# A change to a kernel

A Trainium2 kernel in raw Bass. Each change is traced through the code before it is run; then its result is given, and at the end why.

## The inputs

The reference program's inputs, by name, type and shape:

~~~text
L0_attn_x: float32 [2, 1024, 256]
L0_attn_W_key: float32 [64, 256]
L0_attn_W_value: float32 [64, 256]
L0_attn_W_output: float32 [256, 64]
L0_attn_W_shift: float32 [256, 256]
L0_attn_gate: float32 [256]
L0_attn_time_decay: float32 [64]
L0_attn_time_first: float32 [64]
L0_attn_ln_gamma: float32 [256]
L0_attn_ln_beta: float32 [256]
L0_ffn_W0: float32 [1024, 256]
L0_ffn_bias0: float32 [1024]
L0_ffn_W1: float32 [256, 1024]
L0_ffn_bias1: float32 [256]
L1_attn_Wq: float32 [256, 256]
L1_attn_bq: float32 [256]
L1_attn_Wk: float32 [256, 256]
L1_attn_bk: float32 [256]
L1_attn_Wv: float32 [256, 256]
L1_attn_bv: float32 [256]
L1_attn_Wo: float32 [256, 256]
L1_attn_bo: float32 [256]
L1_ffn_gate_w: float32 [8, 256]
L1_ffn_expert_fc1: float32 [8, 176, 256]
L1_ffn_expert_fc2: float32 [8, 176, 256]
L1_ffn_expert_proj: float32 [8, 256, 176]
L1_ffn_shared_fc1: float32 [704, 256]
L1_ffn_shared_fc2: float32 [704, 256]
L1_ffn_shared_proj: float32 [256, 704]
L1_ffn_shared_gate_w: float32 [1, 256]
~~~

## The kernel

This version passes the check below. Parts that the changes do not touch are left out, as marked.

~~~python
from contextlib import ExitStack
import math
import numpy as np
import concourse.bass as bass
from concourse import mybir
F32, F16 = mybir.dt.float32, mybir.dt.float16
ALU, ACT, AX = mybir.AluOpType, mybir.ActivationFunctionType, mybir.AxisListType
P = 128
B, T, D = 2, 1024, 256
KD = D // P
GT = 4
GW = GT * P
NG = B * T // GW
FF = 1024
FC = FF // P
NST = 64
NE, FE, FS = 8, 176, 704
FM = NE * FE + FS
MC = -(-FM // P)
ML = FM - (MC - 1) * P
NR = NE + 1
# ... lines 22 to 32 stand in the diff
WS = 2.0 ** 8
US = 2.0 ** 4
CS = 2.0 ** 8
SEL = US / (WS * CS)
# ... lines 37 to 45 left out
O_PR = O_F2 + KD * FM
O_AQ = O_PR + MC * D
O_AK = O_AQ + KD * D
O_AV = O_AK + KD * D
O_AO = O_AV + KD * D
# ... lines 51 to 57 stand in the diff
S_B0, S_LW, S_U, S_BQ, S_BK = 0, FC, FC + 1, FC + 2, FC + 4
SCOLS = FC + 6
R_B1, R_G, R_GAM, R_BET, R_BV, R_BO = range(6)
def block_kernel(nc, x_in, w_in, small_in, rows_in, ident_in, sel_in, order_in, masks_in, alibi_in, out):
    ctx = ExitStack()
    with ctx:
        def sb(name, shape, dt):
            return ctx.enter_context(nc.sbuf_tensor(name, shape, dt))
        def sem(name):
            return ctx.enter_context(nc.semaphore(name))
        shared = sb("shared", [P, SHARED // 4], F32)
        def part_of_shared():
            at = [0]
            def part(name, shape, dt):
# ... lines 72 to 74 left out
                assert at[0] <= SHARED, (name, at[0])
# ... lines 76 to 82 left out
        wkv_part, moe_part, att_part = part_of_shared(), part_of_shared(), part_of_shared()
# ... lines 84 to 91 left out
        ve = sb("ve", [P, GT], F32)
        rstd = sb("rstd", [P, GT], F32)
# ... lines 94 to 98 left out
        small = sb("small", [P, SCOLS], F32)
        rows = sb("rows", [P, 6, D], F32)
        ident = sb("ident", [P, P], F16)
# ... lines 102 to 104 left out
        hT = sb("hT", [P, FC, GW], F16)
# ... lines 106 to 129 left out
        zh = wkv_part("zh", [P, GT, D], F16)
        zl = wkv_part("zl", [P, GT, D], F16)
        zTh = wkv_part("zTh", [P, KD, GW], F16)
        zTl = wkv_part("zTl", [P, KD, GW], F16)
        ka = wkv_part("ka", [NST, GW], F32)
        ev = wkv_part("ev", [NST, GW], F32)
        zve = sb("zve", [P, GT], F32)
        zrstd = sb("zrstd", [P, GT], F32)
        kb = wkv_part("kb", [NST, GW], F32)
        wkv = wkv_part("wkv", [NST, GW], F32)
        decay = sb("decay", [NST, 1], F32)
        decayw = wkv_part("decayw", [NST, GW], F32)
        nu = sb("nu", [NST, 1], F32)
# ... lines 143 to 163 stand in the diff
        low_banks = [ctx.enter_context(nc.psum_tensor(f"bank{i}", [P, 512], F32)) for i in range(2)]
        mid = ctx.enter_context(nc.psum_tensor("mid", [P, 4, 512], F32))
        bank = [low_banks[0][:], low_banks[1][:]] + [mid[:, i, :] for i in range(4)]
        ybank = ctx.enter_context(nc.psum_tensor("ybank", [P, 2, 512], F32))
        tp = bank[0].bitcast(F16).rearrange("p (k c) -> p k c", k=KD)
        order4 = order[:].unsqueeze(1).to_broadcast([P, GT, NE])
        tp2 = bank[1].bitcast(F16).rearrange("p (k c) -> p k c", k=KD)
# ... lines 171 to 177 left out
        x_done = sem("x_done")
# ... lines 179 to 181 left out
        ve_done = sem("ve_done")
        rstd_done = sem("rstd_done")
# ... lines 184 to 238 left out
        p32_done = sem("p32_done")
        ph_done = sem("ph_done")
        pl_done = sem("pl_done")
# ... lines 242 to 251 stand in the diff
        mt_ready = sem("mt_ready")
        mT_done = sem("mT_done")
        st_ready = sem("st_ready")
        exp_done = sem("exp_done")
        pv_done = sem("pv_done")
# ... lines 257 to 259 left out
        att_done = sem("att_done")
        ah_done = sem("ah_done")
        al_done = sem("al_done")
        ath_ready = sem("ath_ready")
        atl_ready = sem("atl_ready")
# ... lines 265 to 273 stand in the diff
        def tiles(g, t=0, n=GT):
            return bass.ds(g * GT + t, n)
        def W(parts, col, n, rows_=P):
            return parts[0:rows_, col:col + n]
        def row(i, n):
            return rows[:, i:i + 1, :].to_broadcast([P, n, D])
        def pe_transpose_high(pe, n):
            pe.wait_ge(nh_done, n + 1)
            for t in range(GT):
                for k in range(KD):
                    last = nc.tensor.transpose(tp[:, k, t * P:(t + 1) * P], nh[:, t, k * P:(k + 1) * P], ident[:])
            last.then_inc(th_ready, 1)
        def pe_transpose_low(pe, n, ns):
            pe.wait_ge(nl_done, ns + 1)
            pe.wait_ge(xTh_done, n + 1)
            for t in range(GT):
                for k in range(KD):
                    last = nc.tensor.transpose(tp[:, k, t * P:(t + 1) * P], nl[:, t, k * P:(k + 1) * P], ident[:])
# ... lines 292 to 306 left out
        def pe_ffn(pe, n, f, g, steps):
# ... lines 308 to 315 left out
            def project(c):
                pe.wait_ge(gelu_done, FC * f + c + 1)
                if c == 0:
                    pe.wait_ge(x_done, n + 1)
# ... lines 320 to 336 left out
        def pe_moe(pe, n, ns, m, g, steps):
# ... lines 338 to 351 left out
            def project(c):
                rows_ = P if c < MC - 1 else ML
                pe.wait_ge(ul_done, MC * m + c + 1)
                if c == 0:
                    pe.wait_ge(x_done, n + 1)
# ... lines 357 to 375 left out
        def pe_wkv(pe, n, ns, q, b):
            pe.wait_ge(xTh_done, n + 2)
            pe.wait_ge(xTl_done, ns + 2)
            for j in range(2):
                if j == 0:
                    pe.wait_ge(x_done, n + 1)
# ... lines 382 to 410 left out
            for j in range(2):
                pe.wait_ge(stl_done, q + j + 1)
                if j == 1:
                    pe.wait_ge(x_done, n + 2)
# ... lines 415 to 420 left out
        def act_round(act, n):
# ... lines 422 to 424 left out
            nc.scalar.copy(nh[:], n32[:]).then_inc(nh_done, 1)
        def act_high_out(act, n, g):
            act.wait_ge(th_ready, n + 1)
            nc.scalar.copy(xTh[:, :, tokens(g)], tp).then_inc(xTh_done, 1)
# ... lines 429 to 431 left out
        def act_routes_out(act, m):
            act.wait_ge(ct_ready, m + 1)
            nc.scalar.copy(cT[:], tp[0:2 * NR, 0, :]).then_inc(cT_done, 1)
        def act_weights(act, r):
            for j in range(RING):
                act.wait_ge(w_in_done[j], 16 * (r + 1))
                nc.scalar.activation(wh[:, bass.ds((RING * r + j) * WCH, WCH)], stage[:, j, :], ACT.Copy,
                                     scale=WS).then_inc(w_high, 1)
        def act_ffn(act, f, steps):
            for c in range(FC):
                act.wait_ge(h_ready, FC * f + c + 1)
                nc.scalar.activation(hT[:, c, :], bank[2 + c % 4], ACT.Gelu, bias=small[:, S_B0 + c:S_B0 + c + 1],
                                     scale=1 / WS).then_inc(gelu_done, 1)
                for step in steps.get(c, ()):
                    step(act)
        def act_moe(act, m, steps):
            for c in range(MC):
                rows_ = P if c < MC - 1 else ML
                act.wait_ge(h1_ready, MC * m + c + 1)
                nc.scalar.activation(sg[0:rows_, c % 2, :], bank[2 + c % 2][0:rows_, :], ACT.Silu,
                                     scale=1 / WS).then_inc(silu_done, 1)
                act.wait_ge(u32_done, MC * m + c + 1)
                nc.scalar.copy(uh[0:rows_, c % 2, :], u32[0:rows_, c % 2, :]).then_inc(uh_done, 1)
                for step in steps.get(c, ()):
                    step(act)
        def act_wkv(act, q):
            for j in range(2):
# ... lines 459 to 461 left out
                nc.scalar.copy(zh[:], zn[:]).then_inc(zh_done, 1)
# ... lines 463 to 465 left out
                nc.scalar.copy(zTh[:], tp2).then_inc(zTh_done, 1)
            for j in range(2):
                act.wait_ge(kv_ready, q + j + 1)
                nc.scalar.activation(ka[:], bank[2 + j][0:NST, :], ACT.Exp, scale=-1 / WS).then_inc(ek_done, 1)
# ... lines 470 to 472 left out
                nc.scalar.copy(sth[:, j, :], st32[:, j, :]).then_inc(sth_done, 1)
# ... lines 474 to 476 left out
        def dve_moments(dve, n, g, first=False):
            dve.wait_ge(x_done, 1 if first else n - 2)
# ... lines 479 to 482 left out
            dve.sem_inc(wait_carrier, 1)
# ... lines 484 to 487 left out
            nc.vector.tensor_scalar(ve[:], mv[:, :, 1], EPS, None, ALU.add).then_inc(ve_done, 1)
        def dve_scale(dve, n, g):
            dve.wait_ge(rstd_done, n + 1)
# ... lines 491 to 504 left out
        def dve_skip(dve, n, j):
            dve.wait_ge(n32_done, n + 1)
            nc.vector.tensor_tensor(R[:, j, :, :], n32[:], omg[:].unsqueeze(1).to_broadcast([P, GT, D]),
                                    ALU.mult).then_inc(R_done, 1)
        def dve_routes(dve, m):
# ... lines 510 to 539 left out
            nc.vector.tensor_tensor(s1[:], s1[:], s2[:], ALU.add).then_inc(rt_sel, 1)
            nc.vector.tensor_scalar(comb[:, :, NE:NR], er[:, :, NE:NR], 1.0, None, ALU.add).then_inc(rt_sel, 1)
# ... lines 542 to 545 left out
            nc.vector.tensor_scalar(comb[:, :, NE:NR], er[:, :, NE:NR], CS, None, ALU.mult).then_inc(comb_done, 1)
# ... lines 547 to 558 left out
        def dve_ffn_sum(dve, n, f, g):
            dve.wait_ge(y_ready, n + 1)
            for h in range(2):
                nc.vector.scalar_tensor_tensor(t16[:, h, :].rearrange("p (t d) -> p t d", t=2),
                                               ybank[:, h, :].rearrange("p (t d) -> p t d", t=2), 1 / WS,
                                               row(R_B1, 2), ALU.mult, ALU.add).then_inc(t16_done, 1)
# ... lines 565 to 569 left out
            last.then_inc(x_done, 1)
        def dve_sum(dve, n, g, factor):
# ... lines 572 to 576 left out
            last.then_inc(x_done, 1)
        def dve_moe(dve, m, steps):
            for c in range(MC):
# ... lines 580 to 582 left out
                nc.vector.tensor_tensor(pr[0:rows_, c % 2, :], bank[4 + c % 2][0:rows_, :], sg[0:rows_, c % 2, :],
                                        ALU.mult).then_inc(pr_done, 1)
                dve.wait_ge(pr_done, MC * m + c + 1)
                nc.vector.tensor_tensor(u32[0:rows_, c % 2, :], bank[1][0:rows_, :], pr[0:rows_, c % 2, :],
                                        ALU.mult).then_inc(u32_done, 1)
                for step in steps.get(c, ()):
                    step(dve)
        def dve_wkv(dve, n, q, b):
            for j in range(2):
# ... lines 592 to 598 left out
                nc.vector.tensor_tensor(z[:], z[:], R[:, j, :, :], ALU.add).then_inc(wk_step, 1)
# ... lines 600 to 604 left out
                dve.sem_inc(wait_carrier, 1)
# ... lines 606 to 609 left out
                nc.vector.tensor_scalar(zve[:], mv[:, :, 1], EPS, None, ALU.add).then_inc(zve_done, 1)
# ... lines 611 to 630 left out
            for j in range(2):
                dve.wait_ge(ek_done, q + j + 1)
                nc.vector.tensor_scalar(kb[:], ka[:], 1.0, None, ALU.add).then_inc(wk2_step, 1)
# ... lines 634 to 636 left out
                nc.vector.scalar_tensor_tensor(wkv[:], bank[4 + j][0:NST, :], 1 / WS, ev[:], ALU.mult,
                                               ALU.mult).then_inc(wk2_step, 1)
                dve.wait_ge(wk2_step, 2 * (q + j) + 2)
                nc.vector.tensor_tensor_scan(st32[:, j, :], decayw[:], wkv[:],
                                             0.0 if j == 0 else st32[:, 0, GW - 1:GW], ALU.mult,
                                             ALU.add).then_inc(st_done, 1)
                dve.wait_ge(sth_done, q + j + 1)
                nc.vector.tensor_tensor(stl[:, j, :], st32[:, j, :], sth[:, j, :], ALU.subtract).then_inc(stl_done, 1)
            for j in range(2):
                dve_sum(dve, n + j, 2 * b + j, 1 / WS)
        def pool_root(pool, n, src, dst, src_done, dst_done):
            pool.wait_ge(src_done, n + 1)
            nc.gpsimd.tensor_tensor(dst[:], src[:], mhalf[:], ALU.pow).then_inc(dst_done, 1)
        def pool_moe(pool, m, steps):
            for c in range(MC):
                rows_ = P if c < MC - 1 else ML
                pool.wait_ge(uh_done, MC * m + c + 1)
                nc.gpsimd.tensor_tensor(ul[0:rows_, c % 2, :], u32[0:rows_, c % 2, :], uh[0:rows_, c % 2, :],
                                        ALU.subtract).then_inc(ul_done, 1)
                for step in steps.get(c, ()):
# ... lines 657 to 667 stand in the diff
        def pe_qkv(pe, n, ns, a, g):
            pe.wait_ge(xTh_done, n + 1)
            pe.wait_ge(xTl_done, ns + 1)
            for i, off in enumerate((O_AQ, O_AK)):
                for m in range(KD):
# ... lines 673 to 675 left out
                    for k in range(KD):
                        for j, (ws, xs) in enumerate(((wh, xTh), (wh, xTl), (wl, xTh))):
                            last = nc.tensor.matmul(bank[2 + o % 2], W(ws, off + k * D + m * P, P),
# ... lines 679 to 682 left out
            pe.wait_ge(v_done, a + 1)
            for t in range(GT):
                for j, (xs, ws) in enumerate(((xTh, wh), (xTh, wl), (xTl, wh))):
                    for k in range(KD):
                        last = nc.tensor.matmul(ybank[:, t // 2, (t % 2) * D:(t % 2 + 1) * D], xs[:, k, tokens(g, t, P)],
# ... lines 688 to 690 left out
        def act_qkv(act, a):
            for o in range(4):
                act.wait_ge(qk_ready, 4 * a + o + 1)
                act.wait_ge(pl_done, 4 * a + o + 1)
                q = o < 2
                m = o % 2
                nc.scalar.activation(p32[:, o % 2, :], bank[2 + o % 2], ACT.Identity,
# ... lines 698 to 779 stand in the diff
                                        skip_group_check=True)
            last.then_inc(st_ready, 1)
        def act_exp(act, u, s):
            c0 = span(s)
            act.wait_ge(pv_done, NS * u + s + 1)
            for j in range(QH):
                e = QH * s + j
                act.wait_ge(st_ready, QH * NS * u + e + 1)
                nc.scalar.activation(prob_t[:, s % 2, j, c0:512], bank[e % 2][:, c0:512], ACT.Exp,
                                     scale=1 / SS).then_inc(exp_done, 1)
        def pe_values(pe, u, par, s):
            qc, kt = STEPS[s]
            c0 = span(s)
# ... lines 793 to 799 stand in the diff
        def act_out(act, u, i):
            act.wait_ge(pv_done, NS * u + (HALF, NS)[i] + 2)
            nc.scalar.copy(o32, ybank[:, 0, :]).then_inc(o32_done, 1)
        def pe_out(pe, u, i):
            pe.wait_ge(o32_done, 2 * u + i + 1)
            for t in range(GT):
                last = nc.tensor.transpose(ybank[:, 1, t * P:(t + 1) * P], o32[:, t * P:(t + 1) * P], ident32[:])
            last.then_inc(ot_ready, 1)
        def dve_out(dve, u, i):
            dve.wait_ge(ot_ready, 2 * u + i + 1)
            ot = ybank[:, 1, :].rearrange("p (t j c) -> p t j c", t=GT, j=QH)
            nc.vector.reciprocal(rec[:], ot[:, :, :, DH]).then_inc(rec_done, 1)
            dve.wait_ge(rec_done, 2 * u + i + 1)
            dst = att[:, bass.ds(u * TT + (QC - 1 - i) * GT, GT), :].rearrange("p t (j c) -> p t j c", j=QH)
# ... lines 814 to 855 stand in the diff
            for t in range(GT):
                for k in range(KD):
                    last = nc.tensor.transpose(tp[:, k, t * P:(t + 1) * P], nh[:, t, k * P:(k + 1) * P], ident[:])
# ... lines 859 to 861 left out
            for t in range(GT):
                for k in range(KD):
                    last = nc.tensor.transpose(tp[:, k, t * P:(t + 1) * P], nl[:, t, k * P:(k + 1) * P], ident[:])
            last.then_inc(atl_ready, 1)
            pe.wait_ge(aTl_done, a + 1)
            pe.wait_ge(x_done, n + 1)
            for t in range(GT):
                for j, (xs, ws) in enumerate(((xTh, wh), (xTh, wl), (xTl, wh))):
                    for k in range(KD):
                        last = nc.tensor.matmul(ybank[:, t // 2, (t % 2) * D:(t % 2 + 1) * D], xs[:, k, tokens(g, t, P)],
# ... lines 872 to 874 left out
        def att_rows(b, j):
            return att[:, bass.ds(b * (H // QH) * TT, H // QH * TT), :].rearrange(
                "p (q t) c -> p t q c", t=TT)[:, j * GT:(j + 1) * GT, :, :]
        def quads(v):
# ... lines 879 to 885 stand in the diff
            act.wait_ge(ath_ready, a + 1)
            nc.scalar.copy(xTh[:, :, tokens(2 * b + j)], tp).then_inc(aTh_done, 1)
        def dve_att_project(dve, n, a, b, j):
# ... lines 889 to 893 left out
            for h in range(2):
                last = nc.vector.scalar_tensor_tensor(n32[:, 2 * h:2 * h + 2, :],
                                                      ybank[:, h, :].rearrange("p (t d) -> p t d", t=2), 1 / WS,
                                                      row(R_BO, 2), ALU.mult, ALU.add)
# ... lines 898 to 900 left out
            nc.vector.tensor_tensor(xs, xs, n32[:], ALU.add).then_inc(x_done, 1)
# ... lines 902 to 917 left out
        def pool_next(n):
            return {0: lambda e: pool_root(e, n, ve, rstd, ve_done, rstd_done)}
# ... lines 920 to 922 left out
        def _(sp):
            sp.dma_start(small[:], small_in).then_inc(const_done, 16)
            sp.dma_start(rows[:], rows_in).then_inc(const_done, 16)
            sp.dma_start(ident[:], ident_in).then_inc(const_done, 16)
# ... lines 927 to 930 left out
            sp.dma_start(masks[:], masks_in).then_inc(const_done, 16)
            with sp.Fori(1, NWG) as r:
                for j in range(RING):
# ... lines 934 to 958 stand in the diff
                             x[:, g * GT:(g + 1) * GT, :]).then_inc(out_done, 16)
            sp.wait_ge(out_done, 16 * NG)
        @block.gpsimd
        def _(pool):
            nc.gpsimd.memset(mhalf[:], -0.5).then_inc(pool_set, 1)
            pool.wait_ge(pool_set, 1)
            with pool.Fori(0, 5) as n:
                pool_root(pool, n, ve, rstd, ve_done, rstd_done)
            with pool.Fori(0, B) as b:
                pool_root(pool, 5 + 2 * b, ve, rstd, ve_done, rstd_done)
                for j in range(2):
                    pool_root(pool, 2 * b + j, zve, zrstd, zve_done, zrstd_done)
                pool_root(pool, 6 + 2 * b, ve, rstd, ve_done, rstd_done)
            with pool.Fori(9, 13) as n:
                pool_root(pool, n, ve, rstd, ve_done, rstd_done)
# ... lines 974 to 981 stand in the diff
        @block.tensor
        def _(pe):
            pe.wait_ge(const_done, 6 * 16)
            pe.sem_inc(pv_done, 2)
            pe_transpose_high(pe, 0)
            pe.wait_ge(w_low, 3)
            with pe.Fori(0, NG - 1) as g:
                pe_ffn(pe, g, g, g, {4: [lambda e: pe_transpose_high(e, g + 1)]})
            pe_ffn(pe, 3, 3, 3, {4: [lambda e: pe_transpose_high(e, 4)], 6: [lambda e: pe_transpose_low(e, 4, 0)]})
            with pe.Fori(0, B) as b:
# ... lines 992 to 1002 left out
            def pe_moe_layer(n0, m0, last):
# ... lines 1004 to 1006 left out
                with pe.Fori(0, NG - 1) as g:
# ... lines 1008 to 1012 left out
            pe_moe_layer(12, 0, merged(*[moe_prepare(pe_next(16 + k, SPLIT[16] + k), at)
                                         for k, at in enumerate(LAST_AT)]))
            pe.wait_ge(xTl_done, SPLIT[16] + 3)
            pe_transpose_high(pe, 19)
            pe_transpose_low(pe, 19, SPLIT[16] + 3)
            pe.wait_ge(x_done, 17)
# ... lines 1019 to 1030 stand in the diff
            pe_unit(pe, NQ - 2, 0, NQ // 2 - 1)
            pe_unit(pe, NQ - 1, 1, NQ // 2 - 1, nxt=False)
            with pe.Fori(0, NG) as g:
                pe_att_project(pe, 16 + g, g, g)
# ... lines 1035 to 1038 left out
        def _(act):
            for g in range(NG):
                act.dma_start(x[:, g * GT:(g + 1) * GT, :],
                              x_in[g * GW:(g + 1) * GW, :].rearrange("(t p) d -> p t d", p=P)).then_inc(x_in_done, 16)
            act.sem_inc(exp_done, 2)
            act_weights(act, 0)
            act.wait_ge(const_done, 6 * 16)
            nc.scalar.activation(eg[:], rows[:, R_G, :], ACT.Exp, scale=-1.0).then_inc(act_set, 1)
            nc.scalar.activation(decay[:], small[0:NST, S_LW:S_LW + 1], ACT.Exp).then_inc(act_set, 1)
            nc.scalar.activation(nu[:], small[0:NST, S_U:S_U + 1], ACT.Exp).then_inc(act_set, 1)
            nc.scalar.activation(bq4[:], small[:, S_BQ:S_BQ + KD], ACT.Copy, scale=SS / math.sqrt(DH)).then_inc(act_set, 1)
            nc.scalar.copy(ident32[:], ident[:]).then_inc(act_set, 1)
# ... lines 1051 to 1066 left out
            with act.Fori(0, NG - 1) as g:
# ... lines 1068 to 1071 left out
            def act_moe_layer(n0, m0, last):
                act_exp_routes(act, m0)
                act_routes_out(act, m0)
                with act.Fori(0, NG - 1) as g:
# ... lines 1076 to 1078 left out
                         MC - 1: [lambda e: act_routes_out(e, m0 + g + 1)]}))
                act_moe(act, m0 + NG - 1, last)
            act_moe_layer(12, 0, merged(*[moe_prepare(act_next(16 + k, k), at) for k, at in enumerate(LAST_AT)]))
            act_round(act, 19)
# ... lines 1083 to 1089 stand in the diff
            act_unit(act, NQ - 2, 0)
            act_unit(act, NQ - 1, 1, nxt=False)
            with act.Fori(0, B) as b:
                for j in range(2):
# ... lines 1094 to 1098 left out
        def _(dve):
            nc.vector.memset(decayw[:], 1.0).then_inc(set_done, 1)
            dve.wait_ge(x_in_done, 16 * NG)
            dve.sem_inc(x_done, 1)
            dve.sem_inc(mx_done, 2)
# ... lines 1104 to 1109 stand in the diff
            nc.vector.tensor_scalar(gsc[:], eg[:], 1.0, None, ALU.add).then_inc(set_done, 1)
            dve.wait_ge(set_done, 2)
            nc.vector.tensor_scalar(decayw[:], decayw[:], decay[:], None, ALU.mult).then_inc(set_done, 1)
            nc.vector.tensor_scalar(nu[:], nu[:], -1.0, None, ALU.mult).then_inc(set_done, 1)
            nc.vector.reciprocal(gsc[:], gsc[:]).then_inc(set_done, 1)
            dve.wait_ge(set_done, 5)
            nc.vector.tensor_scalar(omg[:], gsc[:], -1.0, 1.0, ALU.mult, ALU.add).then_inc(set_done, 1)
            dve.wait_ge(set_done, 6)
            nc.vector.tensor_scalar(gsc[:], gsc[:], 1 / WS, None, ALU.mult).then_inc(set_done, 1)
            dve.wait_ge(set_done, 7)
            dve_weights(dve, 1)
            with dve.Fori(0, NG - 1) as g:
# ... lines 1122 to 1139 left out
            with dve.Fori(0, NG - 1) as g:
# ... lines 1141 to 1146 left out
            def dve_moe_layer(n0, m0, last):
                s0 = SPLIT[n0]
                dve_routes(dve, m0)
                with dve.Fori(0, NG - 1) as g:
                    dve_moe(dve, m0 + g, merged(
                        moe_prepare(dve_next(n0 + g + 1, s0 + g + 1, g + 1), 1),
                        {8: [lambda e: dve_routes(e, m0 + g + 1)]}))
                    dve_sum(dve, n0 + g, g, 0.5 / (WS * US))
                dve_moe(dve, m0 + NG - 1, last)
# ... lines 1156 to 1170 stand in the diff
            dve_unit(dve, NQ - 2)
            dve_unit(dve, NQ - 1, nxt=False)
            with dve.Fori(0, B) as b:
                for j in range(2):
                    dve_att_project(dve, 16 + 2 * b + j, 2 * b + j, b, j)
            dve_normalise(dve, 20, 0)
            dve_low(dve, 20, SPLIT[20])
            dve_low_out(dve, SPLIT[20], 0)
            dve_moe_layer(20, NG, {})
# ... lines 1180 to 1185 stand in the diff
    proj[0:NE * FE] = i["L1_ffn_expert_proj"].transpose(0, 2, 1).reshape(NE * FE, D)
    proj[NE * FE:FM] = i["L1_ffn_shared_proj"].T
    w = np.zeros((P, WCOLS), np.float32)
    for at, part in ((O_W0, cols(i["L0_ffn_W0"].T, KD)), (O_W1, cols(i["L0_ffn_W1"].T, FC)),
                     (O_SH, cols(i["L0_attn_W_shift"].T, KD)), (O_WK, cols(i["L0_attn_W_key"].T, KD)),
# ... lines 1191 to 1197 stand in the diff
    small = np.zeros((P, SCOLS), np.float32)
# ... lines 1199 to 1206 stand in the diff
    ident = np.eye(P, dtype=np.float16)
    sel = np.zeros((2 * NR, MC * P), np.float16)
    for j in range(FM):
        e = min(j // FE, NE)
        sel[e, j] = sel[NR + e, j] = SEL
    order = np.broadcast_to(np.arange(NE, 0, -1, dtype=np.float32), (P, NE))
    upper = np.triu(np.full((P, P), MASK, np.float16), 1)
    masks = np.stack([upper, upper.T], 1)
    slopes = np.array([2.0 ** (-0.5 * (h + 1)) for h in range(H)], np.float32)
    scaled = np.tile(slopes, B).astype(np.float64) * SS
# ... lines 1217 to 1228 stand in the diff
    import concourse.bacc as bacc
    from concourse.bass_utils import run_bass_kernel_spmd
    nc = bacc.Bacc("TRN2", target_bir_lowering=False, num_devices=1)
    arrays = {f"in_{k}": np.ascontiguousarray(v) for k, v in packed(inputs).items()}
    args = [nc.dram_tensor(k, a.shape, mybir.dt.from_np(a.dtype), kind="ExternalInput").ap() for k, a in arrays.items()]
    out = nc.dram_tensor("out_x", (B * T, D), F32, kind="ExternalOutput").ap()
    block_kernel(nc, *args, out)
    r = run_bass_kernel_spmd(nc, [arrays], core_ids=[0])
    return r.results[0]["out_x"].reshape(B, T, D)
~~~

## The check

Each version is built for the chip and then run in the instruction-level simulator with its race detector on. The run must end, and the outputs must be finite and agree with the reference within bounds. A version can fail by a data race, a semaphore race, a deadlock, NaN or inf, wrong values, a read of memory that it has not written, or a refusal by the build. The simulator fills memory that was never written with NaN and refuses most reads of bytes that still belong to an earlier tile.

## Change 1, to the kernel above

~~~diff
--- before.py
+++ after.py
@@ -22,11 +22,13 @@
 H = 16
 DH = D // H
 TT = T // P
+HH = H // 2
 QH = 4
 NQ = B * H // QH
 VW = DH + 1
 KR = 4 + 3 * DH
 QC = T // 512
+MU = QH * TT
 SS = 16.0
 MASK = -60000.0
 EPS = 1e-5
@@ -51,7 +53,7 @@
 WCOLS = O_AO + KD * D
 WCH = 1000
 RING = 4
-SHARED = 48 * 1024
+SHARED = 49 * 1024
 NCHUNK = WCOLS // WCH
 NWG = NCHUNK // RING
 assert WCOLS % WCH == 0 and NCHUNK % RING == 0
@@ -143,21 +145,21 @@
         st32 = wkv_part("st32", [NST, 2, GW], F32)
         sth = wkv_part("sth", [NST, 2, GW], F16)
         stl = wkv_part("stl", [NST, 2, GW], F16)
-        qop = att_part("qop", [P, 2, QH, T], F16)
-        kop = att_part("kop", [P, 2, QH, T], F16)
+        qop = att_part("qop", [P, QC, QH * 512], F16).rearrange("p q (j c) -> p q j c", j=QH)
+        kop = att_part("kop", [P, QC, QH * 512], F16).rearrange("p q (j c) -> p q j c", j=QH)
+        vals = att_part("vals", [P, B * 2 * TT * HH * VW], F32)
+        vals_by = vals.rearrange("p (m t h c) -> p m t h c", m=B * 2, t=TT, h=HH)
         prob_t = att_part("prob_t", [P, 2, QH * 512], F32).rearrange("p a (j c) -> p a j c", j=QH)
         rest = prob_t.rearrange("p a j c -> p (a j c)")
         p32 = rest[:, 0:2 * GW].rearrange("p (a c) -> p a c", a=2)
         psplit = rest[:, 2 * GW:4 * GW].bitcast(F16).rearrange("p (a h c) -> p a h c", a=2, h=2)
-        vst = hT[:].rearrange("p a b -> p (a b)").bitcast(F32)[:, 0:GT * H * VW].rearrange(
-            "p (t h c) -> p t h c", t=GT, h=H)
-        vq = hT[:].rearrange("p a b -> p (a b)").bitcast(F32)[:, 0:2 * TT * QH * VW].rearrange(
-            "p (a r) -> p a r", a=2)
         att = stage_raw[:].rearrange("p (t d) -> p t d", d=QH * DH)
         o32 = t16[:].rearrange("p a b -> p (a b)").bitcast(F32)
-        mxs = sb("mxs", [P, QH * TT], F32)
-        mneg = sb("mneg", [P, QH * TT], F16)
-        mT = sb("mT", [QH * TT, 2, P], F16)
+        mxs = sb("mxs", [P, MU], F32)
+        mneg = sb("mneg", [P, QC, MU // QC], F16)
+        vq = hT[:, 1:1 + 2 * TT * QH * VW * 2 // GW + 1, :].rearrange("p a b -> p (a b)").bitcast(F32)[
+            :, 0:2 * TT * QH * VW].rearrange("p (a t r) -> p a t r", a=2, t=TT)
+        mT = hT[0:MU // QC, 0, :].rearrange("p (a h c) -> p a h c", a=2, h=QC)
         masks = sb("masks", [P, 2, P], F16)
         rec = sb("rec", [P, GT, QH], F32)
         bq4 = sb("bq4", [P, KD], F32)
@@ -242,10 +244,13 @@
         v_ready = sem("v_ready")
         v_done = sem("v_done")
         scratch_done = [sem(f"scratch_done{i}") for i in range(2)]
-        vscratch_done = sem("vscratch_done")
-        ones_in = sem("ones_in")
+        pos_done = sem("pos_done")
+        ones_done = sem("ones_done")
+        vones_done = sem("vones_done")
+        vq_done = sem("vq_done")
         op_in = [sem(f"op_in{i}") for i in range(2)]
-        m_in = [sem(f"m_in{i}") for i in range(2)]
+        ql_in = [sem(f"ql_in{i}") for i in range(2)]
+        m_in = [[sem(f"m_in{i}{h}") for h in range(QC)] for i in range(2)]
         s_ready = sem("s_ready")
         mx_done = sem("mx_done")
         mneg_done = sem("mneg_done")
@@ -265,9 +270,7 @@
         aTh_done = sem("aTh_done")
         aTl_done = sem("aTl_done")
         ob_done = sem("ob_done")
-        qs_dram = nc.dram_tensor("scratch_q", [2, B * D, T], F16).ap()
-        ks_dram = nc.dram_tensor("scratch_k", [2, B * D, T], F16).ap()
-        vs_dram = nc.dram_tensor("scratch_v", [NQ, T, QH * VW], F32).ap()
+        op_dram = nc.dram_tensor("scratch_operands", [2, B * 2, KR * HH, T], F16).ap()
         RT_STEPS = 16
         def tokens(g, t=0, n=GW):
             return bass.ds(g * GW + t * P, n)
@@ -657,11 +660,12 @@
                     step(pool)
         STEPS = [(qc, kt) for qc in reversed(range(QC)) for kt in range(4 * (qc + 1))]
         NS = len(STEPS)
-        MU = QH * TT
-        SLOTS = QH * (NS - 3)
-        M_AT = [round(MU * min(1.0, e / SLOTS)) for e in range(QH * NS + 1)]
+        HEAVY = MU // QC
+        M_SLOTS = {}
+        for v in range(MU):
+            slot = 2 + 28 * v // HEAVY if v < HEAVY else 31 + 17 * (v - HEAVY) // HEAVY
+            M_SLOTS.setdefault(slot, []).append(v)
         HALF = 4 * QC
-        IN_DMAS = 9
         def span(s):
             qc, kt = STEPS[s]
             return max(0, kt * P - qc * 512)
@@ -698,82 +702,93 @@
                                      bias=bq4[:, m:m + 1] if q else small[:, S_BK + m:S_BK + m + 1],
                                      scale=SS / math.sqrt(DH) / WS if q else 1 / WS).then_inc(p32_done, 1)
                 act.wait_ge(p32_done, 4 * a + o + 1)
-                act.wait_ge(scratch_done[o % 2], 32 * (2 * a + o // 2 + 1))
+                act.wait_ge(scratch_done[o % 2], 48 * (2 * a + o // 2 + 1))
                 nc.scalar.copy(psplit[:, o % 2, 0, :], p32[:, o % 2, :]).then_inc(ph_done, 1)
-        def dve_qkv(dve, a):
+        def dve_qkv(dve, a, b, j):
             for o in range(4):
                 dve.wait_ge(ph_done, 4 * a + o + 1)
                 nc.vector.tensor_tensor(psplit[:, o % 2, 1, :], p32[:, o % 2, :], psplit[:, o % 2, 0, :],
                                         ALU.subtract).then_inc(pl_done, 1)
             dve.wait_ge(v_ready, a + 1)
-            dve.wait_ge(vscratch_done, 64 * (a + 1))
-            for t in range(GT):
-                last = nc.vector.scalar_tensor_tensor(
-                    vst[:, t, :, 0:DH], ybank[:, t // 2, (t % 2) * D:(t % 2 + 1) * D].rearrange("p (h c) -> p h c", h=H),
-                    1 / WS, rows[:, R_BV, :].rearrange("p (h c) -> p h c", h=H), ALU.mult, ALU.add)
+            for t in range(GT):
+                for m in range(2):
+                    last = nc.vector.scalar_tensor_tensor(
+                        vals_by[:, bass.ds(2 * b + m, 1), j * GT + t, :, 0:DH].rearrange("p m h c -> p (m h) c"),
+                        ybank[:, t // 2, (t % 2) * D + m * P:(t % 2) * D + (m + 1) * P].rearrange(
+                            "p (h c) -> p h c", h=HH), 1 / WS,
+                        rows[:, R_BV, m * P:(m + 1) * P].rearrange("p (h c) -> p h c", h=HH), ALU.mult, ALU.add)
             last.then_inc(v_done, 1)
+        PLACES = (((0, 2), (1,)), ((0, 1), (2,)))
         def sp_qkv(sp, a, b, j):
             for o in range(4):
-                dst = qs_dram if o < 2 else ks_dram
                 for part, done in ((0, ph_done), (1, pl_done)):
                     sp.wait_ge(done, 4 * a + o + 1 + 2 * part)
-                    sp.dma_start(dst[part, bass.ds(b * D + (o % 2) * P, P), j * GW:(j + 1) * GW],
-                                 psplit[:, o % 2, part, :]).then_inc(scratch_done[o % 2], 16)
-            sp.wait_ge(v_done, a + 2)
-            for quad in range(H // QH):
-                dst = vs_dram[bass.ds(b * (H // QH) + quad, 1), j * GW:(j + 1) * GW, :]
-                sp.dma_start(dst.rearrange("u (t p) c -> p (u t) c", p=P),
-                             vst[:, :, quad * QH:(quad + 1) * QH, :].rearrange("p t h c -> p t (h c)")
-                             ).then_inc(vscratch_done, 16)
-        def sp_operands(sp, u, par):
-            for c, (op, src, parts) in enumerate(((qop, qs_dram, (0, 1, 0)), (kop, ks_dram, (0, 0, 1)))):
-                sp.dma_start(op[0:4, par, :, :], alibi_in[c, 0:4, bass.ds(u * QH, QH), :]).then_inc(op_in[par], 16)
-                for i, part in enumerate(parts):
-                    sp.dma_start(op[4 + i * DH:4 + (i + 1) * DH, par, :, :],
-                                 src[part, bass.ds(u * QH * DH, QH * DH), :].rearrange("(j d) n -> d j n", d=DH)
-                                 ).then_inc(op_in[par], 16)
-            sp.dma_start(vq[:, par, :].rearrange("p (t c) -> p t c", t=TT),
-                         vs_dram[bass.ds(u, 1), :, :].rearrange("u (t p) c -> p (u t) c", p=P)).then_inc(op_in[par], 16)
+                    for place in PLACES[o // 2][part]:
+                        row0 = (4 + place * DH) * HH
+                        dst = op_dram[o // 2, bass.ds(2 * b + o % 2, 1), row0:row0 + P, j * GW:(j + 1) * GW]
+                        sp.dma_start(dst.rearrange("m r n -> r (m n)"),
+                                     psplit[:, o % 2, part, :]).then_inc(scratch_done[o % 2], 16)
+        def sp_load(sp, i, par, c, q, done):
+            op = (qop, kop)[c]
+            src = op_dram[c, bass.ds(i, 1), :, q * 512:(q + 1) * 512].rearrange("m (r h) n -> r (m h) n", h=HH)
+            sp.dma_start(op[64 * par:64 * par + KR, q, :, :], src[:, par * QH:(par + 1) * QH, :]).then_inc(done, 16)
+        def sp_load_upper(sp, i, par):
+            sp_load(sp, i, par, 1, 1, op_in[par])
+            sp_load(sp, i, par, 0, 1, op_in[par])
+        def sp_load_lower(sp, i, par):
+            sp_load(sp, i, par, 1, 0, op_in[par])
+            sp_load(sp, i, par, 0, 0, ql_in[par])
+        def block_of(v):
+            return v % HEAVY // GT, GT * (QC - 1 - v // HEAVY) + v % GT
         def pe_max_block(pe, u, par, v):
-            j, qt = v // TT, v % TT
+            j, qt = block_of(v)
+            r0 = 64 * par
             pe.wait_ge(mx_done, MU * u + v + 1)
             dst = mid[:, 2 * (v % 2):2 * (v % 2) + 2, :]
             n = (qt + 1) * P
-            for k0 in range(0, n, 512):
-                w = min(512, n - k0)
-                nc.tensor.matmul(dst[:, k0 // 512, 0:w], qop[0:KR, par, j, qt * P:(qt + 1) * P],
-                                 kop[0:KR, par, j, k0:k0 + w], start=True, stop=False, skip_group_check=True)
+            for q in range(-(-n // 512)):
+                w = min(512, n - q * 512)
+                nc.tensor.matmul(dst[:, q, 0:w], qop[r0:r0 + KR, qt // GT, j, (qt % GT) * P:(qt % GT + 1) * P],
+                                 kop[r0:r0 + KR, q, j, 0:w], start=True, stop=False, skip_group_check=True)
             nc.tensor.matmul(dst[:, qt // 4, (qt % 4) * P:(qt % 4 + 1) * P], ident[:], masks[:, 0, :],
                              start=False, stop=True, skip_group_check=True).then_inc(s_ready, 1)
         def dve_max_block(dve, u, v):
-            qt = v % TT
+            qt = block_of(v)[1]
             dve.wait_ge(s_ready, MU * u + v + 1)
             flat = mid[:, 2 * (v % 2):2 * (v % 2) + 2, :].rearrange("p a b -> p (a b)")
             nc.vector.tensor_reduce(mxs[:, v:v + 1], flat[:, 0:(qt + 1) * P], AX.X, ALU.max).then_inc(mx_done, 1)
-        def dve_max_end(dve, u):
-            dve.wait_ge(mx_done, MU * (u + 1) + 2)
+        def dve_max_end(dve, u, h):
+            dve.wait_ge(mx_done, MU * u + (h + 1) * HEAVY + 2)
             if not isinstance(u, int) or u:
-                dve.wait_ge(mt_ready, u)
-            nc.vector.tensor_scalar(mneg[:], mxs[:], -1.0, None, ALU.mult).then_inc(mneg_done, 1)
-        def pe_max_end(pe, u):
-            pe.wait_ge(mneg_done, u + 1)
-            if not isinstance(u, int) or u:
-                pe.wait_ge(att_done, 2 * u - 1)
-            nc.tensor.transpose(ybank[0:MU, 1, 0:P // 2].bitcast(F16), mneg[:], ident[:]).then_inc(mt_ready, 1)
-        def act_max_end(act, u, par):
-            act.wait_ge(mt_ready, u + 1)
-            nc.scalar.copy(mT[:, par, :], ybank[0:MU, 1, 0:P // 2].bitcast(F16)).then_inc(mT_done, 1)
-        def sp_max_row(sp, u, par):
-            sp.wait_ge(mT_done, u + 1)
-            sp.dma_start(qop[KR:KR + 1, par, :, :].rearrange("p j n -> p (j n)"), mT[:, par, :]).then_inc(m_in[par], 16)
+                dve.wait_ge(mt_ready, 2 * u - 1 + h)
+            nc.vector.tensor_scalar(mneg[:, h, :], mxs[:, h * HEAVY:(h + 1) * HEAVY], -1.0, None,
+                                    ALU.mult).then_inc(mneg_done, 1)
+        def pe_max_end(pe, u, h):
+            pe.wait_ge(mneg_done, 2 * u + h + 1)
+            if h:
+                pe.wait_ge(att_done, 2 * u + 1)
+                pe.wait_ge(mT_done, 2 * u + 1)
+            elif not isinstance(u, int) or u:
+                pe.wait_ge(mT_done, 2 * u)
+            nc.tensor.transpose(ybank[0:HEAVY, 1, 0:P // 2].bitcast(F16), mneg[:, h, :], ident[:]).then_inc(mt_ready, 1)
+        def act_max_end(act, u, par, h):
+            act.wait_ge(mt_ready, 2 * u + h + 1)
+            nc.scalar.copy(mT[:, par, h, :], ybank[0:HEAVY, 1, 0:P // 2].bitcast(F16)).then_inc(mT_done, 1)
+        def sp_max_row(sp, u, par, h):
+            sp.wait_ge(mT_done, 2 * u + h + 1)
+            row0 = 64 * par + KR
+            sp.dma_start(qop[row0:row0 + 1, QC - 1 - h, :, :].rearrange("p j c -> p (j c)"),
+                         mT[:, par, h, :]).then_inc(m_in[par][h], 16)
         def pe_scores(pe, u, par, s, j):
             qc, kt = STEPS[s]
             c0 = span(s)
             e = QH * s + j
             pe.wait_ge(exp_done, QH * NS * u + e + 1)
             diag = kt >= 4 * qc
-            last = nc.tensor.matmul(bank[e % 2][:, c0:512], kop[0:KR + 1, par, j, kt * P:(kt + 1) * P],
-                                    qop[0:KR + 1, par, j, qc * 512 + c0:(qc + 1) * 512], start=True, stop=not diag,
+            r0 = 64 * par
+            last = nc.tensor.matmul(bank[e % 2][:, c0:512],
+                                    kop[r0:r0 + KR + 1, kt // GT, j, (kt % GT) * P:(kt % GT + 1) * P],
+                                    qop[r0:r0 + KR + 1, qc, j, c0:512], start=True, stop=not diag,
                                     skip_group_check=True)
             if diag:
                 last = nc.tensor.matmul(bank[e % 2][:, c0:c0 + P], ident[:], masks[:, 1, :], start=False, stop=True,
@@ -793,7 +808,7 @@
             pe.wait_ge(exp_done, QH * NS * u + QH * (s + 1) + 2)
             for j in range(QH):
                 last = nc.tensor.matmul(ybank[32 * j:32 * j + VW, 0, c0:512],
-                                        vq[:, par, (kt * QH + j) * VW:(kt * QH + j + 1) * VW],
+                                        vq[:, par, kt, j * VW:(j + 1) * VW],
                                         prob_t[:, s % 2, j, c0:512], start=(kt == 0), stop=(kt == 4 * qc + 3),
                                         skip_group_check=True)
             last.then_inc(pv_done, 1)
@@ -814,42 +829,53 @@
             nc.vector.tensor_tensor(dst, ot[:, :, :, 0:DH], rec[:].unsqueeze(3).to_broadcast([P, GT, QH, DH]),
                                     ALU.mult).then_inc(att_done, 1)
         def pe_unit(pe, u, par, i, nxt=True):
-            pe.wait_ge(m_in[par], 16 * (i + 1))
+            pe.wait_ge(vq_done, u + 1)
+            pe.wait_ge(m_in[par][0], 16 * (i + 1))
             for s in range(NS):
+                if s == HALF:
+                    pe.wait_ge(m_in[par][1], 16 * (i + 1))
                 for j in range(QH):
                     pe_scores(pe, u, par, s, j)
-                    if nxt:
-                        if s == 0 and j == 0:
-                            pe.wait_ge(op_in[1 - par], 16 * IN_DMAS * (i + par + 1))
-                        for v in range(M_AT[QH * s + j], M_AT[QH * s + j + 1]):
-                            pe_max_block(pe, u + 1, 1 - par, v)
+                    for v in M_SLOTS.get(QH * s + j, ()) if nxt else ():
+                        if v == 0:
+                            pe.wait_ge(op_in[1 - par], 48 * (i + par + 1))
+                        if v == HEAVY:
+                            pe.wait_ge(ql_in[1 - par], 16 * (i + par + 1))
+                        pe_max_block(pe, u + 1, 1 - par, v)
+                if s == 1:
+                    pe_max_end(pe, u, 1)
+                if s == HALF and nxt:
+                    pe_max_end(pe, u + 1, 0)
                 if s == HALF + 1:
-                    if not nxt:
-                        pe.wait_ge(att_done, 2 * u)
+                    pe.wait_ge(mT_done, 2 * u + (3 if nxt else 2))
                     pe_out(pe, u, 0)
                 if s >= 1:
                     pe_values(pe, u, par, s - 1)
-                if s == HALF + 2 and nxt:
-                    pe_max_end(pe, u + 1)
             pe_values(pe, u, par, NS - 1)
-            if nxt:
-                pe.wait_ge(mT_done, u + 2)
-            pe.wait_ge(att_done, 2 * u + 1)
+            pe.wait_ge(att_done, 2 * u + 2)
             pe_out(pe, u, 1)
         def act_unit(act, u, par, nxt=True):
             for s in range(NS):
                 act_exp(act, u, s)
+                if s == 1:
+                    act_max_end(act, u, par, 1)
                 if s == HALF:
+                    if nxt:
+                        act_max_end(act, u + 1, 1 - par, 0)
                     act_out(act, u, 0)
-                if s == HALF + 2 and nxt:
-                    act_max_end(act, u + 1, 1 - par)
             act_out(act, u, 1)
         def dve_unit(dve, u, nxt=True):
             if nxt:
-                for v in range(MU):
+                for v in range(HEAVY):
                     dve_max_block(dve, u + 1, v)
-                dve_max_end(dve, u + 1)
+                dve_max_end(dve, u + 1, 0)
+                for v in range(HEAVY, HEAVY + 6):
+                    dve_max_block(dve, u + 1, v)
             dve_out(dve, u, 0)
+            if nxt:
+                for v in range(HEAVY + 6, MU):
+                    dve_max_block(dve, u + 1, v)
+                dve_max_end(dve, u + 1, 1)
             dve_out(dve, u, 1)
         def pe_att_project(pe, n, a, g):
             pe.wait_ge(ah_done, a + 1)
@@ -879,7 +905,7 @@
             return v[:].rearrange("p t (q c) -> p t q c", c=QH * DH)
         def act_att_project(act, a, b, j):
             act.wait_ge(al_done, a + 1)
-            act.wait_ge(att_done, 2 * NQ)
+            act.wait_ge(att_done, 2 * NQ + 1)
             for t in range(GT):
                 last = nc.scalar.copy(quads(nh)[:, t], att_rows(b, j)[:, t])
             last.then_inc(ah_done, 1)
@@ -934,25 +960,32 @@
                     sp.wait_ge(w_low, RING * r + j - (RING - 1))
                     sp.dma_start(stage[:, j, :], w_in[:, bass.ds((RING * r + j) * WCH, WCH)]).then_inc(w_in_done[j], 16)
             sp.wait_ge(x_done, 17)
-            for par in range(2):
-                sp.dma_start(kop[KR:KR + 1, par, :, :], alibi_in[1, 4:5, 0:QH, :]).then_inc(ones_in, 16)
-                sp.sem_inc(scratch_done[par], 32)
-            sp.sem_inc(vscratch_done, 64)
+            for c in range(2):
+                sp.dma_start(op_dram[c, :, 0:4 * HH, :], alibi_in[c]).then_inc(pos_done, 16)
+                sp.sem_inc(scratch_done[c], 48)
             with sp.Fori(0, B) as b:
                 for j in range(2):
                     sp_qkv(sp, 2 * b + j, b, j)
+            sp.wait_ge(pos_done, 32)
             for par in range(2):
-                sp.wait_ge(scratch_done[par], 32 * (2 * NG + 1))
-            sp.wait_ge(vscratch_done, 64 * (NG + 1))
-            sp_operands(sp, 0, 0)
-            sp_operands(sp, 1, 1)
-            sp_max_row(sp, 0, 0)
+                sp.wait_ge(scratch_done[par], 48 * (2 * NG + 1))
+            sp.wait_ge(ones_done, 1)
+            for par in range(2):
+                sp_load_upper(sp, 0, par)
+                sp_load_lower(sp, 0, par)
+            sp_max_row(sp, 0, 0, 0)
+            sp_max_row(sp, 0, 0, 1)
             with sp.Fori(0, NQ // 2 - 1) as i:
                 for par in range(2):
-                    sp_max_row(sp, 2 * i + par + 1, 1 - par)
-                    sp.wait_ge(pv_done, NS * (2 * i + par + 1) + 2)
-                    sp_operands(sp, 2 * i + par + 2, par)
-            sp_max_row(sp, NQ - 1, 1)
+                    u = 2 * i + par
+                    sp.wait_ge(st_ready, QH * (NS * u + HALF))
+                    sp_load_upper(sp, i + 1, par)
+                    sp_max_row(sp, u + 1, 1 - par, 0)
+                    sp.wait_ge(st_ready, QH * NS * (u + 1))
+                    sp_load_lower(sp, i + 1, par)
+                    sp_max_row(sp, u + 1, 1 - par, 1)
+            sp_max_row(sp, NQ - 1, 1, 0)
+            sp_max_row(sp, NQ - 1, 1, 1)
             for g in range(NG):
                 sp.wait_ge(x_done, 22 + g)
                 sp.dma_start(out[g * GW:(g + 1) * GW, :].rearrange("(t p) d -> p t d", p=P),
@@ -974,8 +1007,22 @@
             with pool.Fori(0, NG - 1) as g:
                 pool_moe(pool, g, moe_prepare(pool_next(13 + g), 1))
             pool_moe(pool, NG - 1, merged(*[moe_prepare(pool_next(16 + k), at) for k, at in enumerate(LAST_AT)]))
-            for n in (19, 20):
-                pool_root(pool, n, ve, rstd, ve_done, rstd_done)
+            pool.wait_ge(x_done, 17)
+            nc.gpsimd.memset(kop.rearrange("p q j c -> p (q j c)"), 1.0).then_inc(ones_done, 1)
+            pool_root(pool, 19, ve, rstd, ve_done, rstd_done)
+            def pool_values(i, par):
+                nc.gpsimd.tensor_copy(vq[:, par, :, :],
+                                      vals_by[:, bass.ds(i, 1), :, par * QH:(par + 1) * QH, :].rearrange(
+                                          "p m t h c -> p (m t) (h c)")).then_inc(vq_done, 1)
+            pool.wait_ge(v_done, NG + 1)
+            pool.wait_ge(vones_done, 1)
+            for par in range(2):
+                pool_values(0, par)
+            with pool.Fori(0, NQ // 2 - 1) as i:
+                for par in range(2):
+                    pool.wait_ge(pv_done, NS * (2 * i + par + 1) + 2)
+                    pool_values(i + 1, par)
+            pool_root(pool, 20, ve, rstd, ve_done, rstd_done)
             with pool.Fori(0, NG - 1) as g:
                 pool_moe(pool, NG + g, moe_prepare(pool_next(21 + g), 1))
             pool_moe(pool, 2 * NG - 1, {})
@@ -1019,12 +1066,13 @@
             with pe.Fori(0, NG) as g:
                 pe_qkv(pe, 16 + g, SPLIT[16] + g, g, g)
             pe.wait_ge(v_done, NG + 1)
-            pe.wait_ge(op_in[0], 16 * IN_DMAS)
+            pe.wait_ge(op_in[0], 48)
+            pe.wait_ge(ql_in[0], 16)
             for v in range(MU):
                 pe_max_block(pe, 0, 0, v)
-            pe_max_end(pe, 0)
-            pe.wait_ge(mT_done, 1)
-            pe.wait_ge(ones_in, 32)
+            pe_max_end(pe, 0, 0)
+            pe.wait_ge(ones_done, 1)
+            pe.wait_ge(vones_done, 1)
             with pe.Fori(0, NQ // 2 - 1) as i:
                 pe_unit(pe, 2 * i, 0, i)
                 pe_unit(pe, 2 * i + 1, 1, i)
@@ -1083,7 +1131,7 @@
             act_high_out(act, 19, 3)
             with act.Fori(0, NG) as a:
                 act_qkv(act, a)
-            act_max_end(act, 0, 0)
+            act_max_end(act, 0, 0, 0)
             with act.Fori(0, NQ // 2 - 1) as i:
                 act_unit(act, 2 * i, 0)
                 act_unit(act, 2 * i + 1, 1)
@@ -1104,6 +1152,7 @@
             dve.sem_inc(pl_done, 2)
             dve.sem_inc(v_done, 1)
             dve.sem_inc(al_done, 1)
+            dve.sem_inc(att_done, 1)
             dve_normalise(dve, 0, 0, first=True)
             dve_weights(dve, 0)
             dve.wait_ge(act_set, 5)
@@ -1156,15 +1205,17 @@
                 dve_sum(dve, n0 + NG - 1, NG - 1, 0.5 / (WS * US))
             dve_moe_layer(12, 0, merged(*[moe_prepare(dve_next(16 + k, SPLIT[16] + k, k), at)
                                           for k, at in enumerate(LAST_AT)]))
-            nc.vector.memset(vst[:, :, :, DH:VW], 1.0)
             dve_normalise(dve, 19, 3)
             dve_low(dve, 19, SPLIT[16] + 3)
             dve_low_out(dve, SPLIT[16] + 3, 3)
-            with dve.Fori(0, NG) as a:
-                dve_qkv(dve, a)
-            for v in range(MU):
-                dve_max_block(dve, 0, v)
-            dve_max_end(dve, 0)
+            nc.vector.memset(vals.rearrange("p (r c) -> p r c", c=VW)[:, :, DH:VW], 1.0).then_inc(vones_done, 1)
+            with dve.Fori(0, B) as b:
+                for j in range(2):
+                    dve_qkv(dve, 2 * b + j, b, j)
+            for h in range(2):
+                for v in range(h * HEAVY, (h + 1) * HEAVY):
+                    dve_max_block(dve, 0, v)
+                dve_max_end(dve, 0, h)
             with dve.Fori(0, NQ // 2 - 1) as i:
                 dve_unit(dve, 2 * i)
                 dve_unit(dve, 2 * i + 1)
@@ -1180,6 +1231,7 @@
 def packed(i):
     def cols(w, chunks):
         return w.reshape(chunks, P, -1).transpose(1, 0, 2).reshape(P, -1)
+    by_dim = np.arange(D).reshape(2, HH, DH).transpose(0, 2, 1).reshape(D)
     fc1 = np.concatenate([i["L1_ffn_expert_fc1"].reshape(NE * FE, D), i["L1_ffn_shared_fc1"]], 0).T
     fc2 = np.concatenate([i["L1_ffn_expert_fc2"].reshape(NE * FE, D), i["L1_ffn_shared_fc2"]], 0).T
     proj = np.zeros((MC * P, D), np.float32)
@@ -1191,7 +1243,8 @@
                      (O_WV, cols(i["L0_attn_W_value"].T, KD)),
                      (O_RT, cols(np.concatenate([i["L1_ffn_gate_w"], i["L1_ffn_shared_gate_w"]], 0).T, KD)),
                      (O_F1, cols(fc1, KD)), (O_F2, cols(fc2, KD)), (O_PR, cols(proj, MC)),
-                     (O_AQ, cols(i["L1_attn_Wq"].T, KD)), (O_AK, cols(i["L1_attn_Wk"].T, KD)),
+                     (O_AQ, cols(i["L1_attn_Wq"][by_dim].T, KD)),
+                     (O_AK, cols(i["L1_attn_Wk"][by_dim].T, KD)),
                      (O_AV, cols(i["L1_attn_Wv"].T, KD)), (O_AO, cols(i["L1_attn_Wo"].T, KD))):
         w[:, at:at + part.shape[1]] = part
     w[0:NST, O_WO:O_WO + D] = i["L0_attn_W_output"].T
@@ -1199,8 +1252,8 @@
     small[:, S_B0:S_B0 + FC] = i["L0_ffn_bias0"].reshape(FC, P).T
     small[0:NST, S_LW] = i["L0_attn_time_decay"]
     small[0:NST, S_U] = i["L0_attn_time_first"]
-    small[:, S_BQ:S_BQ + KD] = i["L1_attn_bq"].reshape(KD, P).T
-    small[:, S_BK:S_BK + KD] = i["L1_attn_bk"].reshape(KD, P).T
+    small[:, S_BQ:S_BQ + KD] = i["L1_attn_bq"][by_dim].reshape(KD, P).T
+    small[:, S_BK:S_BK + KD] = i["L1_attn_bk"][by_dim].reshape(KD, P).T
     rows = np.stack([i["L0_ffn_bias1"], i["L0_attn_gate"], i["L0_attn_ln_gamma"], i["L0_attn_ln_beta"],
                      i["L1_attn_bv"], i["L1_attn_bo"]])
     rows = np.broadcast_to(rows, (P,) + rows.shape)
@@ -1217,12 +1270,12 @@
     high = scaled.astype(np.float16)
     low = ((scaled - high) * T).astype(np.float16)
     pos = np.arange(T)
-    alibi = np.zeros((2, 5, B * H, T), np.float16)
+    alibi = np.zeros((2, 4, B * H, T), np.float16)
     alibi[0, 0], alibi[0, 2] = high[:, None], low[:, None]
     alibi[0, 1], alibi[0, 3] = -pos, -pos / T
     alibi[1, 0], alibi[1, 2] = pos, pos / T
     alibi[1, 1], alibi[1, 3] = high[:, None], low[:, None]
-    alibi[1, 4] = 1.0
+    alibi = alibi.reshape(2, 4, 2 * B, HH, T).transpose(0, 2, 1, 3, 4).reshape(2, 2 * B, 4 * HH, T)
     return {"x": i["L0_attn_x"].reshape(B * T, D), "w": w, "small": small, "rows": rows, "ident": ident, "sel": sel,
             "order": order, "masks": masks, "alibi": alibi}
 def kernel(**inputs):
~~~

### Trace

1. Hunks in order.
 - Constants: HH=8, MU=QH*TT=32.
 - SHARED is 49 KiB.
 - qop/kop become [P, 2, 4, 512], with the two parities at partitions 0 and 64. New: vals, vq and mT (both inside hT), and mneg in halves.
 - Semaphores: pos_done, ones_done, vones_done, vq_done, ql_in and m_in[par][h] are new. One op_dram replaces three scratch tensors.
 - M_SLOTS replaces M_AT.
 - qkv store, loads, max blocks, max ends and scores are re-indexed.
 - pe_unit, act_unit and dve_unit are reordered. att_done starts at 1.
 - SP loop, Pool's ones and value copies, preludes, and packed()'s by_dim and alibi layout change.

2. Space. qop is 2*2048*2 = 8192 B and kop 8192 B. vals is 4*8*8*17 = 4352 floats = 17408 B, and prob_t is 16384 B. The total is 50176 = 49*1024, so `assert at[0] <= SHARED` holds exactly. vq needs 1088 floats; hT[:, 1:6] gives 1280. mT takes 2*2*128 = 512 halves of hT[0:16, 0]. They are disjoint.

3. Does the permuted layout give the right heads? by_dim gives output row half*128 + d*8 + h. sp_qkv writes rows (4+place*16)*8 onward, thus (r h) order. sp_load reads "m (r h) n -> r (m h) n" and slices heads par*4..par*4+3 of block i. Unit 2i+par starts at head 8i+4par, which agrees. PLACES gives q as (high, low, high) and k as (high, high, low), the same three products as before. The alibi transpose gives [4, 32, T], matching `op_dram[c, :, 0:4 * HH, :]`.

4. scratch_done. Each o issues three DMAs, 48. With the initial 48, ACT's wait 48*(2a+o//2+1) is the exact total of earlier stores. The last wait is 48*9 = 48 + 8*48. Closed.

5. Matmul operands. Both operands start at 64*par with 52 or 53 rows, so they lie inside one 64-row half. Row 52 (or 116) of kop stays 1.0 from Pool's memset: the loads touch only KR=52 rows, and SP waits for ones_done before loading.

6. Can loads overwrite operands in use? The upper load waits st_ready ≥ 4*(12u+8), after which unit u reads only q=0 of both operands. The lower load waits st_ready ≥ 48(u+1). Matmuls complete in program order, as the Trainium skill's TensorE page states. op_in then reaches 48 per round and ql_in 16, as PE expects. Clean.

7. vals and vq. DVE fills columns 0..15 and sets column 16 under vones_done. Pool waits v_done 5 and vones_done 1. Refill of slot par waits pv_done 12(u+1)+2, the end of unit u. PE waits vq_done u+1. These orders hold.

8. ybank bank 1. The h=1 transpose waits att_done 2u+1 (initial 1 plus 2u) and mT_done 2u+1. The next h=0 transpose waits mT_done 2u+2. pe_out(u,0) waits mT_done 2u+3. pe_out(u,1) waits att_done 2u+2. Each reader finishes before the next write.

9. Slots of max blocks. Heavy v=0..15 fall in slots 2..28. Light blocks use `31 + 17 * (v - HEAVY) // HEAVY`: v=16→31, 17→32, 18→33, 19→34, 20→35, 21→36, 22→37, 23→38, 24→39 (136//16=8), 25→40, and 31→46. All are within 0..47.

10. PE's wait in each block of unit u+1: `pe.wait_ge(mx_done, MU * u + v + 1)`, here 32(u+1)+v+1. mx_done begins at 2, so block v needs blocks 0..v-2 reduced. In unit 0, v=23 needs 32+24=56 and v=24 needs 57.

11. DVE's order in dve_unit(0): blocks 0..15 of unit 1, dve_max_end(1,0), blocks 16..21, then `dve_out(dve, u, 0)`. At that point mx_done = 2 + 32 (unit 0) + 22 = 56. dve_out begins with `dve.wait_ge(ot_ready, 2 * u + i + 1)`, which is 1.

12. Does PE signal ot_ready before it needs mx_done 57? The only producer is pe_out, called at `if s == HALF + 1:` with HALF=8, thus s=9, after the whole j loop. Slots 36..39 are in s=9, j=0..3. Slots 36, 37 and 38 run v=21, 22 and 23 (needs 54, 55 and 56, met). Slot 39 runs v=24 and needs 57, while DVE has given 56 and goes no further. pe_out(0,0) stands behind that wait in PE's stream.

13. Could something else lift it? mx_done is raised only by `dve.sem_inc(mx_done, 2)` and by each dve_max_block. Block 22, which would make 57, stands after dve_out in DVE's stream. PE waits for DVE's block 22, and DVE waits for PE's pe_out. No timing changes either stream's order.

14. Does execution reach this point? The prelude reduces all 32 blocks of unit 0. PE's h=1 transpose at s=1 has mneg_done 2 from DVE's prelude and att_done 1. mT_done reaches 2 in ACT's s=1. SP loads both parities before the loop, so op_in[1]=48 and ql_in[1]=16. m_in[0][1] follows SP's second row. At s=8, the transpose for unit 1 has mneg_done 3, since DVE finishes the heavy half before entering dve_out. So PE reaches slot 39.

15. Forecast. Layout, loads, vals and bank 1 close on the printed lines. The split at `HEAVY + 6` in dve_unit stops one block short of what PE needs before pe_out. This cycle occurs in the first unit on every schedule. The kernel is expected to stop in unit 0, with PE at mx_done ≥ 57 and DVE at ot_ready ≥ 1.

Verdict before the run: it deadlocks (chance of passing: 3 in 100).

### Result

The version deadlocked.

~~~text
DeadlockException: Deadlock detected!
simulate(): machine quiescent with 10 timeline(s) still parked — deadlock:
  Core 0: PE waits for DVE, DVE waits for PE.
  The program has branches, so an instruction said to be still to come may never run.
  Core 0: PE is stuck at I-3555 (Matmult, kernel.py:751): mx_done (Sem191) is 56 and must be >= 57. DVE I-9059 (TensorReduce, kernel.py:759) adds 1 on each pass of its loop, and DVE is stuck in that loop at I-9156; 95 more instructions would add to it.
  Core 0: DVE is stuck at I-9156 (Reciprocal, kernel.py:826): ot_ready (Sem199) is 0 and must be >= 1. PE I-3564 (Matmult, kernel.py:821) would add 1, but comes 7 instructions after I-3555, where PE is stuck; 7 more instructions would add to it.
  Core 0: SP is stuck at I-10101 (FusedRegOps, just before kernel.py:734): st_ready (Sem195) is 40 and must be >= 48. PE I-3171 (Matmult, kernel.py:789) adds 1 on each pass of its loop, and PE is stuck in that loop at I-3555; 191 more instructions would add to it.
  Core 0: PL is stuck at I-10113 (FusedRegOps, just before kernel.py:1014): pv_done (Sem197) is 10 and must be >= 14. PE I-3243 (Matmult, kernel.py:810) adds 1 on each pass of its loop, and PE is stuck in that loop at I-3555; 47 more instructions would add to it.
  Core 0: ACT is stuck at I-6791
~~~

## Trying a fix

Steps 10 to 13 found this cycle: PE at line 751 needs `mx_done` 57 for v=24, DVE at line 826 needs `ot_ready` 1. The repair tried here is to reduce block 22 before `dve_out(dve, u, 0)`; moving both range bounds does so and keeps the interleaving.

~~~diff
--- before.py
+++ after.py
@@ -870,9 +870,9 @@
                     dve_max_block(dve, u + 1, v)
                 dve_max_end(dve, u + 1, 0)
-                for v in range(HEAVY, HEAVY + 6):
+                for v in range(HEAVY, HEAVY + 7):
                     dve_max_block(dve, u + 1, v)
             dve_out(dve, u, 0)
             if nxt:
-                for v in range(HEAVY + 6, MU):
+                for v in range(HEAVY + 7, MU):
                     dve_max_block(dve, u + 1, v)
                 dve_max_end(dve, u + 1, 1)
~~~

DVE now brings mx_done to 57 before dve_out, so PE passes v=24 and reaches pe_out. Block 22 itself is issued at slot 37 and needs only 55, so DVE's extra wait closes no new cycle. Block 25 needs 58 and stands after pe_out. Each block is still reduced once, and space is unchanged. The remaining risk is a fault in later units or in the reload paths that the stop hid. Chance of passing: 90 in 100.

The patched version passed the check.

The run confirms that one more reduction ahead of `dve_out` is enough, as the forecast said; it does not show how the version behaves on a chip, where it was not run. The patch cures the fault with the least added order: block 22 leaves the group behind `dve_out`, and all else that the change set out to do stays. The bound `HEAVY + 7` is still a hand count, to be redone whenever the slot formula in `M_SLOTS` or the place of `pe_out` changes.

## Why change 1 failed

The deciding rule comes from the code: each engine's stream holds its wait ahead of the increment that the other needs. Before the change `dve_unit` reduced all `MU` blocks ahead of `dve_out(dve, u, 0)`, so no block waited behind the handshake. The Trainium skill's page on debugging hangs lists an unsatisfiable set of semaphore waits as a cause of kernel hangs, so the kernel would be expected to hang on a chip too (not run).

The trace in hindsight. The forecast was right, and steps 10 to 13 decided it. The message's `st_ready` 40 and `pv_done` 10 match PE past the scores of s=9, with values done for eight steps (2+8). Step 2's sum of 50176 bytes rests on the partly left-out `part` function, although this version ran that far. The failing run settled nothing about steps 6 to 8 in later units. The patched version keeps those lines unchanged and met the check.

To carry over. When one engine's work is split around a handshake by a fixed count while the other engine places the same work by a slot table, count the table's entries ahead of the handshake and check that the split supplies every reduction they wait for.
